# A change to a kernel

A Trainium2 kernel in raw Bass. Each change is traced through the code before it is run; then its result is given, and at the end why.

## The inputs

From the reference program:

~~~python
kernel_name = 'mk_seq_preln_d1_jaxref_r8_fae5c9'
_drawn_inputs = setup_inputs
def setup_inputs(seed: int=0):
    np.random.seed(seed)
    _w = jnp.asarray
    def _L0_attn_setup():
        import math
        import jax, jax.numpy as jnp
        import numpy as np
        B, T, D = (2, 256, 256)
        H = 16
        HD = D // H
        key = jax.random.key(seed)
        k1, k2, k3 = jax.random.split(key, 3)
        x = jax.random.normal(k1, (B, T, D), dtype=jnp.float32)
        w_attn = jax.random.normal(k2, (D, 3 * D), dtype=jnp.float32) * (1.0 / math.sqrt(D))
        w_proj = jax.random.normal(k3, (D, D), dtype=jnp.float32) * (1.0 / math.sqrt(D))
        return {'x': x, 'w_attn': w_attn, 'w_proj': w_proj}
    _L0_attn_in = _L0_attn_setup()
    def _L0_ffn_setup():
        import jax, jax.numpy as jnp
        import numpy as np
        from jax import lax
        H = 256
        I = 128
        E = 32
        K = 4
        SH_I = 256
        EPS = 1e-06
        def _rmsnorm(x, w, eps=EPS):
            var = jnp.mean(jnp.square(x.astype(jnp.float32)), axis=-1, keepdims=True)
            return (x * lax.rsqrt(var + eps)).astype(x.dtype) * w
        key = jax.random.key(seed)
        ks = jax.random.split(key, 8)
        s = lambda d: 1.0 / np.sqrt(d)
        return {'x': jax.random.normal(ks[0], (2, 256, H), jnp.float32), 'norm_w': jnp.ones((H,), jnp.float32), 'router_w': jax.random.normal(ks[1], (E, H), jnp.float32) * s(H), 'w1': jax.random.normal(ks[2], (E, H, 2 * I), jnp.float32) * s(H), 'w2': jax.random.normal(ks[3], (E, I, H), jnp.float32) * s(I), 'sg': jax.random.normal(ks[4], (H, SH_I), jnp.float32) * s(H), 'su': jax.random.normal(ks[5], (H, SH_I), jnp.float32) * s(H), 'sd': jax.random.normal(ks[6], (SH_I, H), jnp.float32) * s(SH_I)}
    _L0_ffn_in = _L0_ffn_setup()
    _d = {'L0_attn_x': _L0_attn_in['x'], 'L0_attn_w_attn': _L0_attn_in['w_attn'], 'L0_attn_w_proj': _L0_attn_in['w_proj'], 'L0_ffn_norm_w': _L0_ffn_in['norm_w'], 'L0_ffn_router_w': _L0_ffn_in['router_w'], 'L0_ffn_w1': _L0_ffn_in['w1'], 'L0_ffn_w2': _L0_ffn_in['w2'], 'L0_ffn_sg': _L0_ffn_in['sg'], 'L0_ffn_su': _L0_ffn_in['su'], 'L0_ffn_sd': _L0_ffn_in['sd']}
    _x0 = _d['L0_attn_x']
    _d['L0_attn_x'] = jax.random.normal(jax.random.fold_in(jax.random.key(seed), 1), (1, 1024, 256), dtype=_x0.dtype)
    del _x0
    return _d
def setup_inputs(seed=0):
    import zlib
    import numpy as np
    out = dict(_drawn_inputs(seed))
    spreads = {'L0_ffn_norm_w': (1.0, 0.2)}
    factors = {}
    for name, (base, spread) in spreads.items():
        noise = np.random.default_rng([zlib.crc32(name.encode()), seed]).standard_normal(out[name].shape)
        drawn = base * np.exp(spread * noise) if base else spread * noise
        out[name] = jnp.asarray(drawn.astype(out[name].dtype))
    for name, factor in factors.items():
        out[name] = (out[name] * factor).astype(out[name].dtype)
    return out
~~~

## The kernel

This version passes the check below. Parts that the changes do not touch are left out, as marked.

~~~python
from contextlib import ExitStack
import concourse.bass as bass
from concourse import mybir
F32 = mybir.dt.float32
F32R = mybir.dt.float32r
BF16 = mybir.dt.bfloat16
I32 = mybir.dt.int32
U32 = mybir.dt.uint32
ALU = mybir.AluOpType
ACT = mybir.ActivationFunctionType
X = mybir.AxisListType.X
P = 128
T, D = 1024, 256
TILES = T // P
DC = D // P
HEADS, HD = 16, 16
QK_SCALE = HD ** -0.5
PARTS = 6
ROWS = 2 + PARTS * HD
VW = HD + 1
EXPERTS, TOPK, INNER = 32, 4, 128
MAX_BLOCKS = (T * TOPK + EXPERTS * (P - 1)) // P
SLOTS = MAX_BLOCKS * P
RING = 4
P_RING = 4
EPS_LN, EPS_RMS = 1e-5, 1e-6
NEG = -1e30
def max_units():
    units, first, last = [], [], []
    for i in range(TILES):
        first.append(len(units))
        width = (i + 1) * P
        w0 = min(width, 512)
        per = 512 // w0
# ... lines 35 to 43 left out
def prob_units():
    units, first = [], []
    for i in range(TILES):
        first.append(len(units))
        per = 2 if i < 4 else 1
        for h in range(0, HEADS, per):
            units.append((i, list(range(h, h + per))))
    return units, first
def layer(nc, x, w_attn, w_proj, norm_w, router_w, w1, w2, sg, su, sd, out):
    A_UNITS, A_FIRST, A_LAST = max_units()
    B_UNITS, B_FIRST = prob_units()
    NB = len(B_UNITS)
    STEPS = NB + 8
# ... lines 57 to 88 left out
    order = [("max_turn", 0)] + [job for jobs in pe_at for job in jobs]
    turn = {job: n for n, job in enumerate(order)}
    ctx = ExitStack()
    with ctx:
        start = nc.sbuf_base + (-nc.sbuf_base) % 64
        end = nc.sbuf_usable_end
        cursor = [start]
        def sb(name, shape, dt, at=None):
            size = int(mybir.dt.size(dt))
            for n in shape[1:]:
                size *= n
            if at is None:
                at = cursor[0]
                cursor[0] += size + (-size) % 64
                assert cursor[0] <= end, (name, cursor[0], end)
            return nc.alloc_sbuf_tensor_at(name, shape, dt, offset=at)
        KB = 1024
        w1_at = cursor[0]
        w1_sb = sb("w1_sb", [P, EXPERTS * DC * D], F32)
        gathered = sb("gathered", [P, TILES * TOPK, D], F32, w1_at)
# ... lines 109 to 115 left out
        ys_sb = sb("ys_sb", [P, RING, D], F32, k_at)
        silu_sb = sb("silu_sb", [P, RING, P], F32, k_at + 4 * KB)
        xs_tok = sb("xs_tok", [P, RING, D], F32, k_at + 16 * KB)
        xs_feat = sb("xs_feat", [P, RING, DC, P], F32, k_at + 20 * KB)
# ... lines 120 to 126 left out
        base = x_sb
        feat_at = cursor[0]
        xn_feat = sb("xn_feat", [P, DC, T], F32)
        h_feat = sb("h_feat", [P, DC, T], F32, feat_at)
        st_at = cursor[0]
        qk_tok = sb("qk_tok", [P, 2, 2 * HEADS, ROWS], BF16)
        rest = sb("rest", [P, 2, 2 * HEADS, HD], F32)
        probs = sb("probs", [P, P_RING, T], F32, st_at)
        onehot = sb("onehot", [P, TILES, TOPK, EXPERTS], F32, st_at)
        slot_of = sb("slot_of", [P, TILES, TOPK, EXPERTS], F32, st_at + 4 * KB)
        below = sb("below", [1, MAX_BLOCKS, EXPERTS], F32, st_at + 8 * KB)
        wa_at = cursor[0]
        wa_sb = sb("wa_sb", [P, DC, 3 * D], F32)
        wp_sb = sb("wp_sb", [P, DC, D], F32)
        sg_sb = sb("sg_sb", [P, DC, D], F32)
        su_sb = sb("su_sb", [P, DC, D], F32)
        sd_sb = sb("sd_sb", [P, DC, D], F32)
        nw_sb = sb("nw_sb", [P, D], F32)
# ... lines 145 to 147 left out
        before_b = sb("before_b", [P, P], BF16)
        ones_b = sb("ones_b", [P, P], BF16)
        future_b = sb("future_b", [P, P], BF16)
        router_sb = sb("router_sb", [EXPERTS, D], F32)
        router_feat = sb("router_feat", [P, DC, EXPERTS], F32)
        powers = sb("powers", [P, 16], F32)
        iota_e = sb("iota_e", [P, EXPERTS], F32)
        iota_b = sb("iota_b", [1, MAX_BLOCKS], F32)
        stats = sb("stats", [P, TILES, 6], F32)
        mean_var = sb("mean_var", [P, TILES, 2], F32)
        var_eps = sb("var_eps", [P, TILES], F32)
        rstd = sb("rstd", [P, TILES], F32)
        row_max = sb("row_max", [P, 2, TILES, HEADS], F32)
        neg_max = sb("neg_max", [HEADS, 2, 2, P], BF16)
# ... lines 162 to 182 left out
        nblk_end = sb("nblk_end", [P, EXPERTS], F32)
        nblk_start = sb("nblk_start", [P, EXPERTS], F32)
        slot_te = sb("slot_te", [P, TILES, EXPERTS], F32, wa_at + KB)
        slot_f = sb("slot_f", [P, TILES * TOPK], F32, wa_at + 5 * KB + 384)
        slot_i = sb("slot_i", [P, TILES * TOPK], I32)
        expert_f = sb("expert_f", [1, MAX_BLOCKS], F32, wa_at + 5 * KB + 512)
        w1_off = sb("w1_off", [1, MAX_BLOCKS], I32)
        w2_off = sb("w2_off", [1, MAX_BLOCKS], I32)
        xs_dram = nc.dram_tensor("xs_dram", [SLOTS, D], F32).ap()
        ys_dram = nc.dram_tensor("ys_dram", [SLOTS, D], F32).ap()
        ps = ctx.enter_context(nc.psum_tensor("ps", [P, 8, 512], F32))
        def sem(name):
            return ctx.enter_context(nc.semaphore(name))
        x_loaded = [sem(f"x_loaded{n}") for n in range(4)]
        wa_loaded, wp_loaded, router_loaded = sem("wa_loaded"), sem("wp_loaded"), sem("router_loaded")
        nw_loaded, shared_loaded = sem("nw_loaded"), sem("shared_loaded")
        w1_loaded, w2_loaded, xs_cleared = sem("w1_loaded"), sem("w2_loaded"), sem("xs_cleared")
# ... lines 200 to 211 left out
        scored, exped, masked, summed = sem("scored"), sem("exped"), sem("masked"), sem("summed")
        sums_cleared, o_copied = sem("sums_cleared"), sem("o_copied")
        misc_made, misc_used = sem("misc_made"), sem("misc_used")
        var_ready, rstd2_ready, h_ready = sem("var_ready"), sem("rstd2_ready"), sem("h_ready")
        base_ready, top_ready, top_exped = sem("base_ready"), sem("top_ready"), sem("top_exped")
        chosen_ready, ranked, slots_ready = sem("chosen_ready"), sem("ranked"), sem("slots_ready")
        offsets_ready = sem("offsets_ready")
        shared_up, shared_silu, shared_ready = sem("shared_up"), sem("shared_silu"), sem("shared_ready")
        shared_down, shared_added = sem("shared_down"), sem("shared_added")
        scattered = sem("scattered")
        xs_loaded = [sem(f"xs_loaded{r}") for r in range(RING)]
        ys_stored = [sem(f"ys_stored{r}") for r in range(RING)]
        xs_turned, xs_ready, gate_up = sem("xs_turned"), sem("xs_ready"), sem("gate_up")
        silu_ready, act_ready, act_turned = sem("silu_ready"), sem("act_ready"), sem("act_turned")
        act_feat_ready, down, ys_ready = sem("act_feat_ready"), sem("down"), sem("ys_ready")
        row_gathered = [sem(f"row_gathered{t}") for t in range(TILES)]
        combined, stored = sem("combined"), sem("stored")
        x_d = x.rearrange("a (t p) d -> p (a t) d", p=P)
        out_d = out.rearrange("a (t p) d -> p (a t) d", p=P)
        def part(j, heads, n, count=1, step=1):
            v = qk_tok[:, j % 2, heads, 2:ROWS].rearrange("p h (s d) -> p h s d", s=PARTS)
            return v[:, :, n:n + (count - 1) * step + 1:step, :]
        queries, keys = slice(0, HEADS), slice(HEADS, 2 * HEADS)
        def over_blocks(engine, step):
            head = 2 * RING - 1
            turns = (MAX_BLOCKS - RING - head) // RING
            for b in range(head):
                step(b, b, b % RING, b // RING)
            with engine.Fori(0, turns) as it:
                for n in range(head, head + RING):
                    step(it * RING + n, n, n % RING, it + n // RING)
            for b in range(head + turns * RING, MAX_BLOCKS + 2):
                step(b, b, b % RING, b // RING)
        block = ctx.enter_context(nc.Block())
        @block.sync
        def _(sp):
            for n in range(4):
                sp.dma_start(x_sb[:, 2 * n:2 * n + 2, :], x_d[:, 2 * n:2 * n + 2, :]).then_inc(x_loaded[n], 16)
            sp.dma_start(router_sb[:, :], router_w).then_inc(router_loaded, 16)
            sp.dma_start(wa_sb[:, :, :], w_attn.rearrange("(c p) n -> p c n", p=P)).then_inc(wa_loaded, 16)
            sp.dma_start(wp_sb[:, :, :], w_proj.rearrange("(c p) n -> p c n", p=P)).then_inc(wp_loaded, 16)
            sp.dma_start(nw_sb[:, :], norm_w.rearrange("(a n) -> a n", a=1).broadcast_to([P, D])).then_inc(nw_loaded, 16)
            for dst, src in ((sg_sb, sg), (su_sb, su), (sd_sb, sd)):
                sp.dma_start(dst[:, :, :], src.rearrange("(c p) n -> p c n", p=P)).then_inc(shared_loaded, 16)
            sp.wait_ge(zeros_ready, 1)
            sp.dma_start(xs_dram.rearrange("(b p) d -> p b d", p=P),
                         zeros[:, :].unsqueeze(1).broadcast_to([P, MAX_BLOCKS, D])).then_inc(xs_cleared, 16)
            w1_v = w1_sb[:, :].rearrange("p (e c n) -> p e c n", e=EXPERTS, c=DC)
            for c in range(DC):
                sp.dma_start(w1_v[:, :, c, :], w1[:, c * P:(c + 1) * P, :].rearrange("e p n -> p e n")).then_inc(w1_loaded, 16)
            for i in range(TILES):
                sp.wait_ge(misc_used, turn["max_turn", i] + 1)
                sp.wait_ge(rows_scored, A_LAST[i] + 1)
                for part in range(2):
                    sp.dma_start(q_stack[part:part + 1, :, i * P:(i + 1) * P],
                                 neg_max[:, i % 2, part, :]).then_inc(max_placed[i % 2], 16)
            sp.wait_ge(summed, NB)
            sp.dma_start(w2_sb[:, :].rearrange("p (e n) -> p e n", e=EXPERTS),
                         w2.rearrange("e p n -> p e n")).then_inc(w2_loaded, 16)
            def load(b, r):
                sp.dma_start(xs_tok[:, r, :], xs_dram[bass.ts(b, P), :]).then_inc(xs_loaded[r], 16)
            sp.wait_ge(scattered, 16 * TILES * TOPK)
            for b in range(RING):
                load(b, b)
            def step(b, n, r, q):
                if n + RING < MAX_BLOCKS:
                    sp.wait_ge(xs_turned, b + 1)
                    load(b + RING, r)
                if n >= 2:
                    r2 = (r - 2) % RING
                    sp.wait_ge(ys_ready, b - 1)
                    sp.dma_start(ys_dram[bass.ts(b - 2, P), :], ys_sb[:, r2, :]).then_inc(ys_stored[r2], 16)
            over_blocks(sp, step)
            for t in range(TILES):
                sp.wait_ge(combined, t + 1)
                sp.dma_start(out_d[:, t, :], base[:, t, :]).then_inc(stored, 16)
            sp.wait_ge(stored, 16 * TILES)
        @block.gpsimd
        def _(pool):
            steps = [0]
            def link(ins):
                steps[0] += 1
                ins.then_inc(pool_step, 1)
                pool.wait_ge(pool_step, steps[0])
# ... lines 296 to 301 left out
            pool.tensor_copy(ident_b[:, :], ident[:, :])
            link(pool.memset(future_b[:, :], 0.0))
            pool.affine_select(out=future_b[:, :], in_=future_b[:, :], compare_op=ALU.is_ge, fill=NEG, base=0,
                               pattern=[[-1, P]], channel_multiplier=1)
            pool.affine_select(out=before_b[:, :], in_=ones_b[:, :], compare_op=ALU.is_gt, fill=0.0, base=0,
                               pattern=[[1, P]], channel_multiplier=-1)
            pool.iota(iota_e[:, :], [[1, EXPERTS]], base=0, channel_multiplier=0, allow_small_or_imprecise_dtypes=True)
            link(pool.iota(iota_b[:, :], [[1, MAX_BLOCKS]], base=0, channel_multiplier=0,
                           allow_small_or_imprecise_dtypes=True))
            pool.memset(v_ext[:, :, :, HD:VW], 1.0).then_inc(consts, 1)
            for g in range(2):
                pool.wait_ge(stats_ready, g + 1)
                pool.tensor_tensor(rstd[:, 4 * g:4 * g + 4], var_eps[:, 4 * g:4 * g + 4], powers[:, 0:4],
                                   ALU.pow).then_inc(rstd_ready, 1)
            both = slice(0, 2 * HEADS)
            for j in range(TILES):
                pool.wait_ge(rest_ready, 2 * (j + 1))
                pool.tensor_copy(part(j, both, 4), rest[:, j % 2, :, :].unsqueeze(2)).then_inc(b_ready, 1)
                pool.wait_ge(b_ready, j + 1)
                pool.tensor_copy(part(j, queries, 3), part(j, queries, 4))
                pool.tensor_copy(part(j, keys, 2), part(j, keys, 4)).then_inc(copies_ready, 1)
            def mask(u):
                i, heads = B_UNITS[u]
                pool.wait_ge(exped, u + 1)
                v = probs[:, u % P_RING, :].rearrange("p (a q) -> p a q", a=2 if len(heads) == 2 else 1)
                v = v[:, :, i * P:(i + 1) * P]
                pool.affine_select(out=v, in_=v, compare_op=ALU.is_ge, fill=0.0, base=0,
                                   pattern=[[0, len(heads)], [1, P]], channel_multiplier=-1).then_inc(masked, 1)
            for u in range(STEPS):
                if u < NB:
                    mask(u)
                for _, i in pool_at[u]:
# ... lines 334 to 339 left out
                    pool.wait_ge(h_ready, i + 1)
                    pool.tensor_tensor(base[:, i, :], x_sb[:, i, :], ln2[:, :], ALU.add).then_inc(base_ready, 1)
                    if i + 1 < TILES:
                        pool.wait_ge(base_ready, i + 1)
            pool.wait_ge(slots_ready, 1)
            pool.wait_ge(xs_cleared, 16)
            for n in range(TILES * TOPK):
                pool.indirect_dma_start(xs_dram, bass.IndirectOffsetOnAxis(slot_i[:, n:n + 1], 0),
                                        h_tok[:, n // TOPK, :], None).then_inc(scattered, 16)
            for r in range(RING):
                pool.wait_ge(ys_stored[r], 16 * len(range(r, MAX_BLOCKS, RING)))
            for n in range(TILES * TOPK):
                pool.indirect_dma_start(gathered[:, n, :], None, ys_dram,
                                        bass.IndirectOffsetOnAxis(slot_i[:, n:n + 1], 0)).then_inc(row_gathered[n // TOPK], 16)
        @block.tensor
        def _(pe):
            pe.wait_ge(consts, 1)
            pe.wait_ge(router_loaded, 16)
            for c in range(DC):
                last = pe.transpose(ps[:, 7, c * EXPERTS:(c + 1) * EXPERTS], router_sb[:, c * P:(c + 1) * P],
                                    ident[0:EXPERTS, 0:EXPERTS])
            last.then_inc(router_turned, 1)
            def turn_xn(j):
                pe.wait_ge(xn_ready, j + 1)
                if j >= 2:
                    pe.wait_ge(xn_feat_ready, j - 1)
                for c in range(DC):
                    last = pe.transpose(ps[:, j % 2, c * P:(c + 1) * P], xn[:, j, c * P:(c + 1) * P], ident[:, :])
                last.then_inc(xn_turned, 1)
# ... lines 369 to 381 left out
            def stack(j):
                pe.wait_ge(copies_ready, j + 1)
                pe.wait_ge(c_ready, 2 * (j + 1))
                for g in range(4):
                    n = 2 * j + g // 2
                    if n:
                        pe.wait_ge(stack_ready[g % 2], n)
                    bank = ps[0:ROWS, 6 + g % 2, :].bitcast(BF16)
                    for h in range(8):
                        last = pe.transpose(bank[:, h * P:(h + 1) * P], qk_tok[:, j % 2, 8 * g + h, :], ident_b[:, :])
                    last.then_inc(stacked[g % 2], 1)
# ... lines 393 to 406 left out
            def score_rows(a):
                i, heads, k0, kw, part, diagonal = A_UNITS[a]
                if a >= 2:
                    pe.wait_ge(row_maxed, a - 1)
                for n, h in enumerate(heads):
                    last = pe.matmul(ps[:, a % 2, n * kw:(n + 1) * kw], q_stack[0:ROWS, h, i * P:(i + 1) * P],
                                     k_stack[0:ROWS, h, k0:k0 + kw], start=True, stop=not diagonal)
                    if diagonal:
                        last = pe.matmul(ps[:, a % 2, (n + 1) * kw - P:(n + 1) * kw], ident_b[:, :], future_b[:, :],
                                         start=False, stop=True)
                last.then_inc(rows_scored, 1)
            def turn_max(i):
                if i >= 4:
                    pe.wait_ge(max_joined, i - 3)
                else:
                    pe.wait_ge(row_maxed, A_LAST[i] + 1)
                return pe.transpose(ps[0:HEADS, 7, 0:P], row_max[:, 0, i, :], ident[:, :])
# ... lines 424 to 498 left out
            pe.wait_ge(shared_loaded, 48)
            pe.wait_ge(row_maxed, len(A_UNITS))
            pe.wait_ge(exped, NB)
            pe.wait_ge(misc_used, len(order))
            def up(n):
                chunk, inner = n // 2, n % 2
                bank = 2 * (n % 3)
                if n >= 3:
                    pe.wait_ge(shared_ready, n - 2)
                for w, b in ((sg_sb, bank), (su_sb, bank + 1)):
                    for c in range(DC):
                        last = pe.matmul(ps[:, b, :], w[:, c, inner * P:(inner + 1) * P],
                                         h_feat[:, c, chunk * 512:(chunk + 1) * 512], start=(c == 0), stop=(c == DC - 1))
                last.then_inc(shared_up, 1)
# ... lines 513 to 527 left out
            for t in range(TILES):
                if t % 4 == 0:
                    pe.wait_ge(shared_ready, 2 * (t // 4) + 2)
                if t >= 2:
                    pe.wait_ge(shared_added, t - 1)
                for c in range(2):
                    last = pe.matmul(ps[:, 6 + t % 2, 0:D], shared_act[:, c, t * P:(t + 1) * P],
                                     sd_sb[:, c, :], start=(c == 0), stop=(c == 1))
                last.then_inc(shared_down, 1)
            pe.wait_ge(w1_loaded, 16 * DC)
            pe.wait_ge(w2_loaded, 16)
            pe.wait_ge(offsets_ready, 1)
            pe.wait_ge(shared_ready, 4)
            def turn_x(b, n, r, q):
                pe.wait_ge(xs_loaded[r], 16 * q + 16)
                for c in range(DC):
                    last = pe.transpose(ps[:, 2 + n % 2, c * P:(c + 1) * P], xs_tok[:, r, c * P:(c + 1) * P], ident[:, :])
                last.then_inc(xs_turned, 1)
            def step(b, n, r, q):
                if n < MAX_BLOCKS:
                    at = pe.value_load(w1_off[0:1, bass.ds(b, 1)], min_val=0, max_val=(EXPERTS - 1) * DC * D)
                    pe.wait_ge(xs_ready, b + 1)
                    for c in range(DC):
                        last = pe.matmul(ps[:, n % 2, 0:D], xs_feat[:, r, c, :], w1_sb[:, bass.ds(at + c * D, D)],
                                         start=(c == 0), stop=(c == DC - 1))
                    last.then_inc(gate_up, 1)
                if 1 <= n <= MAX_BLOCKS:
                    pe.wait_ge(act_ready, b)
                    pe.transpose(ps[:, 4 + (n - 1) % 2, 0:P], act_sb[:, (r - 1) % RING, :], ident[:, :]).then_inc(act_turned, 1)
                if n + 1 < MAX_BLOCKS:
                    turn_x(b + 1, n + 1, (r + 1) % RING, q + int(r == RING - 1))
                if n >= 2:
                    at = pe.value_load(w2_off[0:1, bass.ds(b - 2, 1)], min_val=0, max_val=(EXPERTS - 1) * D)
                    pe.wait_ge(act_feat_ready, b - 1)
                    pe.matmul(ps[:, 6 + n % 2, 0:D], act_feat[:, (r - 2) % RING, :], w2_sb[:, bass.ds(at, D)],
                              start=True, stop=True).then_inc(down, 1)
            turn_x(0, 0, 0, 0)
            over_blocks(pe, step)
        @block.scalar
        def _(act):
            act.wait_ge(router_turned, 1)
            act.activation(router_feat[:, :, :].rearrange("p c e -> p (c e)"), ps[:, 7, 0:DC * EXPERTS],
                           ACT.Copy).then_inc(router_ready, 1)
            def turn_xn_copy(j):
                act.wait_ge(xn_turned, j + 1)
                act.activation(xn_feat[:, :, j * P:(j + 1) * P],
                               ps[:, j % 2, 0:D].rearrange("p (c q) -> p c q", c=DC), ACT.Copy).then_inc(xn_feat_ready, 1)
            turn_xn_copy(0)
            for j in range(TILES + 1):
                if j + 1 < TILES:
                    turn_xn_copy(j + 1)
                if j < TILES:
                    act.wait_ge(qk_made, j + 1)
                    if j == 0:
                        act.wait_ge(stack_consts, 1)
                    if j >= 2:
                        act.wait_ge(stacked[1], 2 * (j - 1))
                    for heads, first, step, scale in ((queries, 0, 1, QK_SCALE), (keys, 1, 2, 1.0)):
                        act.activation(part(j, heads, first, 3, step),
                                       ps[:, 2 + j % 2, heads.start * HD:heads.stop * HD].rearrange(
                                           "p (h d) -> p h d", d=HD).unsqueeze(2).broadcast_to([P, HEADS, 3, HD]),
                                       ACT.Copy, scale=scale).then_inc(a_ready, 1)
                if j:
                    for g, dst in enumerate((q_stack, k_stack)):
                        act.wait_ge(stacked[0], 2 * (j - 1) + g + 1)
                        act.activation(dst[0:ROWS, 0:8, (j - 1) * P:j * P],
                                       ps[0:ROWS, 6, :].bitcast(BF16).rearrange("p (h q) -> p h q", h=8),
                                       ACT.Copy).then_inc(stack_ready[0], 1)
            def exp(u):
                i, heads = B_UNITS[u]
                act.wait_ge(scored, u + 1)
                if u >= P_RING:
                    act.wait_ge(summed, u - P_RING + 1)
                bank = 2 + 2 * (u % 2)
                if len(heads) == 2:
# ... lines 603 to 609 left out
            def job(what, i):
                act.wait_ge(misc_made, turn[what.replace("copy", "turn"), i] + 1)
                dst = y_feat[:, :, :] if what == "y_copy" else h_feat[:, :, i * P:(i + 1) * P]
                act.activation(dst, ps[:, 7, 0:D].rearrange("p (c q) -> p c q", c=DC), ACT.Copy).then_inc(misc_used, 1)
            for u in range(STEPS):
                for i in act_first[u]:
                    act.wait_ge(summed, B_FIRST[i + 1] if i + 1 < TILES else NB)
                    if i:
                        act.wait_ge(misc_made, turn["o_turn", i - 1] + 1)
                    act.activation(o_sb[:, :, :].rearrange("p g q -> p (g q)"), ps[:, 6, :], ACT.Copy).then_inc(o_copied, 1)
                if u < NB:
                    exp(u)
                for what, i in act_at[u]:
                    job(what, i)
            act.wait_ge(top_ready, TILES)
            act.activation(top_e[:, :, :], top_d[:, :, :], ACT.Exp).then_inc(top_exped, 1)
            act.wait_ge(summed, NB)
            for n in range(4):
                chunk, inner = n // 2, n % 2
                act.wait_ge(shared_up, n + 1)
                act.activation(shared_sig[:, inner, chunk * 512:(chunk + 1) * 512], ps[:, 2 * (n % 3), :],
                               ACT.Silu).then_inc(shared_silu, 1)
            def step(b, n, r, q):
                if n < MAX_BLOCKS:
                    act.wait_ge(gate_up, b + 1)
                    act.activation(silu_sb[:, r, :], ps[:, n % 2, 0:P], ACT.Silu).then_inc(silu_ready, 1)
                if n + 1 < MAX_BLOCKS:
                    turn_x_copy(b + 1, n + 1, (r + 1) % RING)
            def turn_x_copy(b, n, r):
                act.wait_ge(xs_turned, b + 1)
                act.activation(xs_feat[:, r, :, :].rearrange("p c q -> p (c q)"), ps[:, 2 + n % 2, 0:D],
                               ACT.Copy).then_inc(xs_ready, 1)
            turn_x_copy(0, 0, 0)
            over_blocks(act, step)
        @block.vector
        def _(dve):
            steps = [0]
            def link(ins):
                steps[0] += 1
                ins.then_inc(dve_step, 1)
                dve.wait_ge(dve_step, steps[0])
            def note(ins):
                steps[0] += 1
                ins.then_inc(dve_step, 1)
            note(dve.memset(qk_tok[:, :, 0:HEADS, 0:2], 0.0))
            dve.memset(qk_tok[:, :, HEADS:2 * HEADS, 0:2], 1.0).then_inc(stack_consts, 1)
            for g in range(2):
# ... lines 657 to 663 left out
                dve.tensor_scalar(var_eps[:, 4 * g:4 * g + 4], mean_var[:, 4 * g:4 * g + 4, 1], EPS_LN, None,
                                  ALU.add).then_inc(stats_ready, 1)
            def normalise(j):
                dve.wait_ge(rstd_ready, j // 4 + 1)
                dve.tensor_scalar(xn[:, j, :], x_sb[:, j, :], mean_var[:, j, 0:1], rstd[:, j:j + 1],
                                  ALU.subtract, ALU.mult).then_inc(xn_ready, 1)
            normalise(0)
            normalise(1)
            for j in range(TILES + 1):
                if j + 2 < TILES:
                    normalise(j + 2)
                if j < TILES:
# ... lines 676 to 678 left out
                    for heads, scale in ((queries, QK_SCALE), (keys, 1.0)):
                        dve.scalar_tensor_tensor(out=rest[:, j % 2, heads, :],
                                                 in0=ps[:, 2 + j % 2, heads.start * HD:heads.stop * HD].rearrange(
                                                     "p (h d) -> p h d", d=HD), scalar=scale,
                                                 in1=qk_tok[:, j % 2, heads, 2 + HD:2 + 2 * HD],
                                                 op0=ALU.mult, op1=ALU.subtract).then_inc(rest_ready, 1)
                    dve.wait_ge(v_made, j + 1)
                    if j == 0:
# ... lines 687 to 705 left out
            def maximum(a):
                i, heads, k0, kw, part, _ = A_UNITS[a]
                dve.wait_ge(rows_scored, a + 1)
                dve.tensor_reduce(row_max[:, part, i, heads[0]:heads[-1] + 1],
                                  ps[:, a % 2, 0:len(heads) * kw].rearrange("p (h k) -> p h k", h=len(heads)),
                                  X, ALU.max).then_inc(row_maxed, 1)
            def job(what, i):
# ... lines 713 to 724 left out
                elif what == "norm":
# ... lines 726 to 730 left out
                    dve.tensor_tensor(y_tok[:, :].rearrange("p (h d) -> p h d", h=HEADS), sums[:, :, 0:HD],
                                      denom[:, :].unsqueeze(2).broadcast_to([P, HEADS, HD]), ALU.mult).then_inc(misc_used, 1)
                elif what == "residual":
                    dve.wait_ge(misc_made, turn["proj", i] + 1)
# ... lines 735 to 744 left out
                    dve.scalar_tensor_tensor(out=var_args[:, i % 2, 1:2], in0=var_args[:, i % 2, 0:1], scalar=EPS_RMS,
                                             in1=var, op0=ALU.mult, op1=ALU.add).then_inc(var_ready, 1)
                elif what == "h":
                    dve.wait_ge(rstd2_ready, i + 1)
                    link(dve.tensor_scalar(h_raw[:, :], x_sb[:, i, :], mean_var2[:, i % 2, 0:1], rstd2[:, i % 2, 1:2],
                                           ALU.subtract, ALU.mult))
                    if i == 0:
                        dve.wait_ge(nw_loaded, 16)
                    dve.tensor_tensor(h_tok[:, i, :], h_raw[:, :], nw_sb[:, :], ALU.mult).then_inc(h_ready, 1)
                    dve.wait_ge(h_ready, i + 1)
                elif what == "top":
# ... lines 756 to 771 left out
                    for a in a_at[u]:
                        maximum(a)
            dve.wait_ge(dve_step, steps[0])
            link(dve.tensor_copy(idx_f[:, :, :], top_i[:, :, 0:TOPK]))
            onehot_v = onehot[:, :, :, :].rearrange("p t k e -> p (t k) e")
            dve.wait_ge(summed, NB)
            link(dve.tensor_tensor(onehot_v, iota_e[:, :].unsqueeze(1).broadcast_to([P, TILES * TOPK, EXPERTS]),
                                   idx_f[:, :, :].rearrange("p t k -> p (t k)").unsqueeze(2).broadcast_to(
                                       [P, TILES * TOPK, EXPERTS]), ALU.is_equal))
            with nc.allow_low_precision(reason="a token chooses an expert once or not: 0 or 1"):
                dve.tensor_reduce(chosen[:, :, :], onehot[:, :, :, :].rearrange("p t k e -> p t e k"),
                                  X, ALU.add).then_inc(chosen_ready, 1)
            dve.wait_ge(ranked, 1)
            counts = ps[:, 6, 256:256 + EXPERTS]
# ... lines 786 to 796 left out
            link(dve.tensor_reduce(slot_f[:, :], slot_of[:, :, :, :].rearrange("p t k e -> p (t k) e"), X, ALU.add))
            dve.tensor_copy(slot_i[:, :], slot_f[:, :]).then_inc(slots_ready, 1)
            def shared(n):
                chunk, inner = n // 2, n % 2
                cols = slice(chunk * 512, (chunk + 1) * 512)
                dve.wait_ge(shared_silu, n + 1)
                dve.tensor_tensor(shared_act[:, inner, cols], shared_sig[:, inner, cols], ps[:, 2 * (n % 3) + 1, :],
                                  ALU.mult).then_inc(shared_ready, 1)
            shared(0)
            dve.wait_ge(base_ready, TILES)
            link(dve.tensor_tensor(below[:, :, :], nblk_end[0:1, :].unsqueeze(1).broadcast_to([1, MAX_BLOCKS, EXPERTS]),
                                   iota_b[:, :].unsqueeze(2).broadcast_to([1, MAX_BLOCKS, EXPERTS]), ALU.is_le))
            link(dve.tensor_reduce(expert_f[:, :], below[:, :, :], X, ALU.add))
            note(dve.tensor_scalar(w1_off[:, :], expert_f[:, :], float(EXPERTS - 1), float(DC * D), ALU.min, ALU.mult))
            dve.tensor_scalar(w2_off[:, :], expert_f[:, :], float(EXPERTS - 1), float(D), ALU.min,
                              ALU.mult).then_inc(offsets_ready, 1)
            for n in range(1, 4):
                shared(n)
            dve.wait_ge(top_exped, 1)
            link(dve.tensor_reduce(top_sum[:, :], top_e[:, :, :], X, ALU.add))
            link(dve.reciprocal(top_sum[:, :], top_sum[:, :]))
            note(dve.tensor_tensor(top_w[:, :, :], top_e[:, :, :],
                                   top_sum[:, :].unsqueeze(2).broadcast_to([P, TILES, TOPK]), ALU.mult))
            for t in range(TILES):
                dve.wait_ge(shared_down, t + 1)
                dve.wait_ge(base_ready, t + 1)
                dve.tensor_tensor(base[:, t, :], base[:, t, :], ps[:, 6 + t % 2, 0:D],
                                  ALU.add).then_inc(shared_added, 1)
            def step(b, n, r, q):
                if 1 <= n <= MAX_BLOCKS:
                    dve.wait_ge(act_turned, b)
                    dve.tensor_copy(act_feat[:, (r - 1) % RING, :], ps[:, 4 + (n - 1) % 2, 0:P]).then_inc(act_feat_ready, 1)
                if n < MAX_BLOCKS:
                    dve.wait_ge(silu_ready, b + 1)
                    dve.tensor_tensor(act_sb[:, r, :], silu_sb[:, r, :], ps[:, n % 2, P:2 * P], ALU.mult).then_inc(act_ready, 1)
                if n >= 2:
                    r2 = (r - 2) % RING
                    dve.wait_ge(down, b - 1)
                    if n - 2 >= RING:
                        dve.wait_ge(ys_stored[r2], 16 * (q if r >= 2 else q - 1))
                    dve.tensor_copy(ys_sb[:, r2, :], ps[:, 6 + n % 2, 0:D]).then_inc(ys_ready, 1)
            over_blocks(dve, step)
            for t in range(TILES):
                dve.wait_ge(row_gathered[t], 16 * TOPK)
                for k in range(TOPK):
                    ins = dve.scalar_tensor_tensor(out=base[:, t, :], in0=gathered[:, TOPK * t + k, :],
                                                   scalar=top_w[:, t, k:k + 1], in1=base[:, t, :],
                                                   op0=ALU.mult, op1=ALU.add)
                    if k < TOPK - 1:
                        link(ins)
                    else:
                        ins.then_inc(combined, 1)
_INS = ["L0_attn_x", "L0_attn_w_attn", "L0_attn_w_proj", "L0_ffn_norm_w", "L0_ffn_router_w", "L0_ffn_w1",
        "L0_ffn_w2", "L0_ffn_sg", "L0_ffn_su", "L0_ffn_sd"]
def kernel(**inputs):
# ... lines 852 to 857 left out
    for name in _INS:
        a = _np.ascontiguousarray(inputs[name])
        arrays[f"in_{name}"] = a
        args.append(nc.dram_tensor(f"in_{name}", a.shape, _mybir.dt.from_np(a.dtype), kind="ExternalInput").ap())
    args.append(nc.dram_tensor("out_x", (1, T, D), F32, kind="ExternalOutput").ap())
# ... lines 863 to 866 left out
~~~

## The check

Each version is built for the chip and then run in the instruction-level simulator with its race detector on. The run must end, and the outputs must be finite and agree with the reference within bounds. A version can fail by a data race, a semaphore race, a deadlock, NaN or inf, wrong values, a read of memory that it has not written, or a refusal by the build. The simulator fills memory that was never written with NaN and refuses most reads of bytes that still belong to an earlier tile.

## Change 1, to the kernel above

~~~diff
--- before.py
+++ after.py
@@ -22,6 +22,7 @@
 MAX_BLOCKS = (T * TOPK + EXPERTS * (P - 1)) // P
 SLOTS = MAX_BLOCKS * P
 RING = 4
+OFF_PAD = 5
 P_RING = 4
 EPS_LN, EPS_RMS = 1e-5, 1e-6
 NEG = -1e30
@@ -135,6 +136,9 @@
         onehot = sb("onehot", [P, TILES, TOPK, EXPERTS], F32, st_at)
         slot_of = sb("slot_of", [P, TILES, TOPK, EXPERTS], F32, st_at + 4 * KB)
         below = sb("below", [1, MAX_BLOCKS, EXPERTS], F32, st_at + 8 * KB)
+        pos_onehot = sb("pos_onehot", [P, TILES * TOPK, P], BF16, st_at)
+        block_onehot = sb("block_onehot", [P, TILES * TOPK, MAX_BLOCKS], BF16, st_at + 8 * KB)
+        block_row = sb("block_row", [P, 2, TILES * TOPK, MAX_BLOCKS], BF16, feat_at)
         wa_at = cursor[0]
         wa_sb = sb("wa_sb", [P, DC, 3 * D], F32)
         wp_sb = sb("wp_sb", [P, DC, D], F32)
@@ -151,8 +155,11 @@
         router_sb = sb("router_sb", [EXPERTS, D], F32)
         router_feat = sb("router_feat", [P, DC, EXPERTS], F32)
         powers = sb("powers", [P, 16], F32)
-        iota_e = sb("iota_e", [P, EXPERTS], F32)
-        iota_b = sb("iota_b", [1, MAX_BLOCKS], F32)
+        iota_row = sb("iota_row", [P, P], F32)
+        iota_e, iota_b = iota_row[:, 0:EXPERTS], iota_row[0:1, 0:MAX_BLOCKS]
+        partition = sb("partition", [P, 1], F32)
+        spare_row = sb("spare_row", [P, 1], F32)
+        row_base = sb("row_base", [P, TILES * TOPK], F32)
         stats = sb("stats", [P, TILES, 6], F32)
         mean_var = sb("mean_var", [P, TILES, 2], F32)
         var_eps = sb("var_eps", [P, TILES], F32)
@@ -186,10 +193,14 @@
         slot_f = sb("slot_f", [P, TILES * TOPK], F32, wa_at + 5 * KB + 384)
         slot_i = sb("slot_i", [P, TILES * TOPK], I32)
         expert_f = sb("expert_f", [1, MAX_BLOCKS], F32, wa_at + 5 * KB + 512)
-        w1_off = sb("w1_off", [1, MAX_BLOCKS], I32)
-        w2_off = sb("w2_off", [1, MAX_BLOCKS], I32)
+        w_off = sb("w_off", [1, OFF_PAD + MAX_BLOCKS + RING], I32)
+        place = sb("place", [P, 2, TILES * TOPK], I32)
+        place_f = sb("place_f", [P, 2, TILES * TOPK], F32)
+        unused = sb("unused", [P, MAX_BLOCKS], F32)
+        row_i = sb("row_i", [P, MAX_BLOCKS], I32)
+        row_now = sb("row_now", [P, RING], I32)
         xs_dram = nc.dram_tensor("xs_dram", [SLOTS, D], F32).ap()
-        ys_dram = nc.dram_tensor("ys_dram", [SLOTS, D], F32).ap()
+        pair_dram = nc.dram_tensor("pair_dram", [T * TOPK + P, D], F32).ap()
         ps = ctx.enter_context(nc.psum_tensor("ps", [P, 8, 512], F32))
         def sem(name):
             return ctx.enter_context(nc.semaphore(name))
@@ -215,7 +226,8 @@
         var_ready, rstd2_ready, h_ready = sem("var_ready"), sem("rstd2_ready"), sem("h_ready")
         base_ready, top_ready, top_exped = sem("base_ready"), sem("top_ready"), sem("top_exped")
         chosen_ready, ranked, slots_ready = sem("chosen_ready"), sem("ranked"), sem("slots_ready")
-        offsets_ready = sem("offsets_ready")
+        offsets_ready, places_ready, places_scaled = sem("offsets_ready"), sem("places_ready"), sem("places_scaled")
+        rows_found, rows_ready, row_picked = sem("rows_found"), sem("rows_ready"), sem("row_picked")
         shared_up, shared_silu, shared_ready = sem("shared_up"), sem("shared_silu"), sem("shared_ready")
         shared_down, shared_added = sem("shared_down"), sem("shared_added")
         scattered = sem("scattered")
@@ -256,9 +268,9 @@
             sp.wait_ge(zeros_ready, 1)
             sp.dma_start(xs_dram.rearrange("(b p) d -> p b d", p=P),
                          zeros[:, :].unsqueeze(1).broadcast_to([P, MAX_BLOCKS, D])).then_inc(xs_cleared, 16)
-            w1_v = w1_sb[:, :].rearrange("p (e c n) -> p e c n", e=EXPERTS, c=DC)
+            w1_v = w1_sb[:, :].rearrange("p (c e n) -> p c e n", e=EXPERTS, c=DC)
             for c in range(DC):
-                sp.dma_start(w1_v[:, :, c, :], w1[:, c * P:(c + 1) * P, :].rearrange("e p n -> p e n")).then_inc(w1_loaded, 16)
+                sp.dma_start(w1_v[:, c, :, :], w1[:, c * P:(c + 1) * P, :].rearrange("e p n -> p e n")).then_inc(w1_loaded, 16)
             for i in range(TILES):
                 sp.wait_ge(misc_used, turn["max_turn", i] + 1)
                 sp.wait_ge(rows_scored, A_LAST[i] + 1)
@@ -277,11 +289,13 @@
                 if n + RING < MAX_BLOCKS:
                     sp.wait_ge(xs_turned, b + 1)
                     load(b + RING, r)
-                if n >= 2:
-                    r2 = (r - 2) % RING
-                    sp.wait_ge(ys_ready, b - 1)
-                    sp.dma_start(ys_dram[bass.ts(b - 2, P), :], ys_sb[:, r2, :]).then_inc(ys_stored[r2], 16)
             over_blocks(sp, step)
+            for r in range(RING):
+                sp.wait_ge(ys_stored[r], 16 * len(range(r, MAX_BLOCKS, RING)))
+            for t in range(TILES):
+                sp.dma_start(gathered[:, TOPK * t:TOPK * (t + 1), :],
+                             pair_dram[TOPK * t * P:TOPK * (t + 1) * P, :].rearrange("(k p) d -> p k d", p=P)
+                             ).then_inc(row_gathered[t], 16)
             for t in range(TILES):
                 sp.wait_ge(combined, t + 1)
                 sp.dma_start(out_d[:, t, :], base[:, t, :]).then_inc(stored, 16)
@@ -305,8 +319,11 @@
                                pattern=[[-1, P]], channel_multiplier=1)
             pool.affine_select(out=before_b[:, :], in_=ones_b[:, :], compare_op=ALU.is_gt, fill=0.0, base=0,
                                pattern=[[1, P]], channel_multiplier=-1)
-            pool.iota(iota_e[:, :], [[1, EXPERTS]], base=0, channel_multiplier=0, allow_small_or_imprecise_dtypes=True)
-            link(pool.iota(iota_b[:, :], [[1, MAX_BLOCKS]], base=0, channel_multiplier=0,
+            pool.iota(iota_row[:, :], [[1, P]], base=0, channel_multiplier=0, allow_small_or_imprecise_dtypes=True)
+            pool.iota(partition[:, :], [[0, 1]], base=0, channel_multiplier=1, allow_small_or_imprecise_dtypes=True)
+            pool.iota(spare_row[:, :], [[0, 1]], base=T * TOPK + P, channel_multiplier=1,
+                      allow_small_or_imprecise_dtypes=True)
+            link(pool.iota(row_base[:, :], [[P, TILES * TOPK]], base=P, channel_multiplier=0,
                            allow_small_or_imprecise_dtypes=True))
             pool.memset(v_ext[:, :, :, HD:VW], 1.0).then_inc(consts, 1)
             for g in range(2):
@@ -346,11 +363,16 @@
             for n in range(TILES * TOPK):
                 pool.indirect_dma_start(xs_dram, bass.IndirectOffsetOnAxis(slot_i[:, n:n + 1], 0),
                                         h_tok[:, n // TOPK, :], None).then_inc(scattered, 16)
-            for r in range(RING):
-                pool.wait_ge(ys_stored[r], 16 * len(range(r, MAX_BLOCKS, RING)))
-            for n in range(TILES * TOPK):
-                pool.indirect_dma_start(gathered[:, n, :], None, ys_dram,
-                                        bass.IndirectOffsetOnAxis(slot_i[:, n:n + 1], 0)).then_inc(row_gathered[n // TOPK], 16)
+            pool.wait_ge(rows_ready, 1)
+            def step(b, n, r, q):
+                if n >= 2:
+                    r2 = (r - 2) % RING
+                    pool.wait_ge(ys_ready, b - 1)
+                    pool.tensor_copy(row_now[:, r2:r2 + 1], row_i[:, bass.ds(b - 2, 1)]).then_inc(row_picked, 1)
+                    pool.wait_ge(row_picked, b - 1)
+                    pool.indirect_dma_start(pair_dram, bass.IndirectOffsetOnAxis(row_now[:, r2:r2 + 1], 0),
+                                            ys_sb[:, r2, :], None).then_inc(ys_stored[r2], 16)
+            over_blocks(pool, step)
         @block.tensor
         def _(pe):
             pe.wait_ge(consts, 1)
@@ -534,6 +556,15 @@
                     last = pe.matmul(ps[:, 6 + t % 2, 0:D], shared_act[:, c, t * P:(t + 1) * P],
                                      sd_sb[:, c, :], start=(c == 0), stop=(c == 1))
                 last.then_inc(shared_down, 1)
+            table = ps[:, 4, 0:MAX_BLOCKS]
+            pe.wait_ge(shared_ready, 4)
+            pe.wait_ge(places_ready, 3)
+            pe.wait_ge(places_scaled, 1)
+            for n in range(TILES * TOPK):
+                for half in range(2):
+                    last = pe.matmul(table, pos_onehot[:, n, :], block_row[:, half, n, :], start=(n + half == 0),
+                                     stop=(n + half == TILES * TOPK))
+            last.then_inc(rows_found, 1)
             pe.wait_ge(w1_loaded, 16 * DC)
             pe.wait_ge(w2_loaded, 16)
             pe.wait_ge(offsets_ready, 1)
@@ -543,12 +574,20 @@
                 for c in range(DC):
                     last = pe.transpose(ps[:, 2 + n % 2, c * P:(c + 1) * P], xs_tok[:, r, c * P:(c + 1) * P], ident[:, :])
                 last.then_inc(xs_turned, 1)
+            offsets = [pe.alloc_register(f"offset{n}") for n in range(2 * RING)]
+            def group(b):
+                pe.load(offsets, w_off[0:1, bass.ds(b - RING + OFF_PAD, 2 * RING)])
+            def offset(back):
+                return pe.snap(offsets[RING + back], min_val=0, max_val=(EXPERTS - 1) * D)
             def step(b, n, r, q):
+                g = (r - (RING - 1)) % RING
+                if g == 0:
+                    group(b)
                 if n < MAX_BLOCKS:
-                    at = pe.value_load(w1_off[0:1, bass.ds(b, 1)], min_val=0, max_val=(EXPERTS - 1) * DC * D)
+                    at = offset(g)
                     pe.wait_ge(xs_ready, b + 1)
                     for c in range(DC):
-                        last = pe.matmul(ps[:, n % 2, 0:D], xs_feat[:, r, c, :], w1_sb[:, bass.ds(at + c * D, D)],
+                        last = pe.matmul(ps[:, n % 2, 0:D], xs_feat[:, r, c, :], w1_sb[:, bass.ds(at + c * EXPERTS * D, D)],
                                          start=(c == 0), stop=(c == DC - 1))
                     last.then_inc(gate_up, 1)
                 if 1 <= n <= MAX_BLOCKS:
@@ -557,11 +596,12 @@
                 if n + 1 < MAX_BLOCKS:
                     turn_x(b + 1, n + 1, (r + 1) % RING, q + int(r == RING - 1))
                 if n >= 2:
-                    at = pe.value_load(w2_off[0:1, bass.ds(b - 2, 1)], min_val=0, max_val=(EXPERTS - 1) * D)
+                    at = offset(g - 2)
                     pe.wait_ge(act_feat_ready, b - 1)
                     pe.matmul(ps[:, 6 + n % 2, 0:D], act_feat[:, (r - 2) % RING, :], w2_sb[:, bass.ds(at, D)],
                               start=True, stop=True).then_inc(down, 1)
             turn_x(0, 0, 0, 0)
+            group(-1)
             over_blocks(pe, step)
         @block.scalar
         def _(act):
@@ -629,6 +669,8 @@
                 act.wait_ge(shared_up, n + 1)
                 act.activation(shared_sig[:, inner, chunk * 512:(chunk + 1) * 512], ps[:, 2 * (n % 3), :],
                                ACT.Silu).then_inc(shared_silu, 1)
+            act.wait_ge(places_ready, 2)
+            act.activation(block_row[:, 1, :, :], block_onehot[:, :, :], ACT.Copy, scale=partition[:, 0:1]).then_inc(places_scaled, 1)
             def step(b, n, r, q):
                 if n < MAX_BLOCKS:
                     act.wait_ge(gate_up, b + 1)
@@ -775,7 +817,7 @@
             link(dve.tensor_copy(idx_f[:, :, :], top_i[:, :, 0:TOPK]))
             onehot_v = onehot[:, :, :, :].rearrange("p t k e -> p (t k) e")
             dve.wait_ge(summed, NB)
-            link(dve.tensor_tensor(onehot_v, iota_e[:, :].unsqueeze(1).broadcast_to([P, TILES * TOPK, EXPERTS]),
+            link(dve.tensor_tensor(onehot_v, iota_e.unsqueeze(1).broadcast_to([P, TILES * TOPK, EXPERTS]),
                                    idx_f[:, :, :].rearrange("p t k -> p (t k)").unsqueeze(2).broadcast_to(
                                        [P, TILES * TOPK, EXPERTS]), ALU.is_equal))
             with nc.allow_low_precision(reason="a token chooses an expert once or not: 0 or 1"):
@@ -805,13 +847,29 @@
             shared(0)
             dve.wait_ge(base_ready, TILES)
             link(dve.tensor_tensor(below[:, :, :], nblk_end[0:1, :].unsqueeze(1).broadcast_to([1, MAX_BLOCKS, EXPERTS]),
-                                   iota_b[:, :].unsqueeze(2).broadcast_to([1, MAX_BLOCKS, EXPERTS]), ALU.is_le))
+                                   iota_b.unsqueeze(2).broadcast_to([1, MAX_BLOCKS, EXPERTS]), ALU.is_le))
             link(dve.tensor_reduce(expert_f[:, :], below[:, :, :], X, ALU.add))
-            note(dve.tensor_scalar(w1_off[:, :], expert_f[:, :], float(EXPERTS - 1), float(DC * D), ALU.min, ALU.mult))
-            dve.tensor_scalar(w2_off[:, :], expert_f[:, :], float(EXPERTS - 1), float(D), ALU.min,
+            link(dve.memset(w_off[:, :], 0))
+            dve.tensor_scalar(w_off[:, OFF_PAD:OFF_PAD + MAX_BLOCKS], expert_f[:, :], float(EXPERTS - 1), float(D), ALU.min,
                               ALU.mult).then_inc(offsets_ready, 1)
-            for n in range(1, 4):
-                shared(n)
+            shared(1)
+            link(dve.tensor_scalar(place[:, 0, :], slot_i[:, :], P - 1, None, ALU.bitwise_and))
+            link(dve.tensor_scalar(place[:, 1, :], slot_i[:, :], 7, None, ALU.arith_shift_right))
+            link(dve.tensor_copy(place_f[:, :, :], place[:, :, :]))
+            pairs = TILES * TOPK
+            dve.tensor_tensor(pos_onehot[:, :, :], iota_row[:, :].unsqueeze(1).broadcast_to([P, pairs, P]),
+                              place_f[:, 0, :].unsqueeze(2).broadcast_to([P, pairs, P]),
+                              ALU.is_equal).then_inc(places_ready, 1)
+            shared(2)
+            dve.tensor_tensor(block_onehot[:, :, :],
+                              iota_row[:, 0:MAX_BLOCKS].unsqueeze(1).broadcast_to([P, pairs, MAX_BLOCKS]),
+                              place_f[:, 1, :].unsqueeze(2).broadcast_to([P, pairs, MAX_BLOCKS]),
+                              ALU.is_equal).then_inc(places_ready, 1)
+            shared(3)
+            dve.wait_ge(places_ready, 2)
+            dve.tensor_tensor(block_row[:, 0, :, :], block_onehot[:, :, :],
+                              row_base[:, :].unsqueeze(2).broadcast_to([P, pairs, MAX_BLOCKS]),
+                              ALU.mult).then_inc(places_ready, 1)
             dve.wait_ge(top_exped, 1)
             link(dve.tensor_reduce(top_sum[:, :], top_e[:, :, :], X, ALU.add))
             link(dve.reciprocal(top_sum[:, :], top_sum[:, :]))
@@ -822,6 +880,11 @@
                 dve.wait_ge(base_ready, t + 1)
                 dve.tensor_tensor(base[:, t, :], base[:, t, :], ps[:, 6 + t % 2, 0:D],
                                   ALU.add).then_inc(shared_added, 1)
+            dve.wait_ge(rows_found, 1)
+            table = ps[:, 4, 0:MAX_BLOCKS]
+            link(dve.tensor_scalar(unused[:, :], table, float(P), spare_row[:, 0:1], ALU.is_lt, ALU.mult))
+            dve.scalar_tensor_tensor(out=row_i[:, :], in0=table, scalar=-float(P), in1=unused[:, :],
+                                     op0=ALU.add, op1=ALU.add).then_inc(rows_ready, 1)
             def step(b, n, r, q):
                 if 1 <= n <= MAX_BLOCKS:
                     dve.wait_ge(act_turned, b)
@@ -837,7 +900,7 @@
                     dve.tensor_copy(ys_sb[:, r2, :], ps[:, 6 + n % 2, 0:D]).then_inc(ys_ready, 1)
             over_blocks(dve, step)
             for t in range(TILES):
-                dve.wait_ge(row_gathered[t], 16 * TOPK)
+                dve.wait_ge(row_gathered[t], 16)
                 for k in range(TOPK):
                     ins = dve.scalar_tensor_tensor(out=base[:, t, :], in0=gathered[:, TOPK * t + k, :],
                                                    scalar=top_w[:, t, k:k + 1], in1=base[:, t, :],
~~~

### Trace

1. Hunks in order.
- `OFF_PAD = 5` is added.
- `pos_onehot`, `block_onehot` and `block_row` are overlaid on `st_at` and `feat_at`.
- One `iota_row` replaces `iota_e` and `iota_b`; `partition`, `spare_row` and `row_base` are new.
- `w_off` replaces two offset rows; `place`, `place_f`, `unused`, `row_i` and `row_now` are new; `pair_dram` replaces `ys_dram`.
- Five semaphores are added.
- SP loads w1 in c-major layout, drops the ys stores, and gathers with plain DMAs.
- Pool gains iotas and scatters ys inside `over_blocks`.
- PE gains a table matmul in bank 4 and grouped register loads.
- ACT scales `block_row[:, 1]`.
- DVE builds the one-hots and `row_i`, and waits for 16 per tile.

2. Sizes. `MAX_BLOCKS` = (4096 + 4064)//128 = 63. `pos_onehot` takes 32·128·2 = 8192 bytes at `st_at`, over `onehot` and `slot_of`, and ends where `block_onehot` (4032 bytes) starts over `below`. `block_row` is 2·32·63·2 = 8064 bytes, inside the 8192 bytes of `h_feat`. New rows grow SBUF by about 1.3 KiB; the total cannot be formed because allocations are left out.

3. Are the overlaid bytes still being read? `slot_of` is last read by `link(dve.tensor_reduce(slot_f...` and `below` by `link(dve.tensor_reduce(expert_f...`. Both precede the new writes, with waits. `probs` ended at `dve.wait_ge(summed, NB)`. `h_feat` is read by `up(n)`: ACT writes half 1 only after `act.wait_ge(shared_up, 4)`, and DVE writes half 0 after `shared(3)`, which follows `shared_silu` 4. All four `up` groups are then complete.

4. DVE reads `slot_i` without waiting for `slots_ready`. Is that a stale read? The Trainium skill warns that back-to-back Vector instructions need a semaphore. Between them stand several `link` instructions, whose waits confirm completion of later instructions on this strict-FIFO engine. That covers the earlier copy. `place`, `place_f` and `w_off` are linked likewise, and `block_onehot` is read back after `dve.wait_ge(places_ready, 2)`.

5. Arithmetic of the table. With slot s of pair (p, n), `place` holds s & 127 and s >> 7, integer operations on int32. `row_base` is 128 + 128n, at most 4096, a multiple of 128 and exact in bf16; `partition` is at most 127 and exact. So table[pos, block] = 128 + 128n + p, summed exactly in fp32. `start` holds only at n=0, half=0; `stop` needs n+half = 32, met only at n=31, half=1. A used entry gives row 128n + p. An empty one gives 0 − 128 + 4224 + p = 4096 + p, inside the 4224 rows.

6. Does the gather use the same row order? `"(k p) d -> p k d"` over rows 512t to 512t+511 puts 128(4t+k)+p at `gathered[p, 4t+k]`. All 4096 used rows are written once, so no unwritten DRAM is read.

7. Bank 4. `up(2)` used banks 4 and 5; `pe.wait_ge(shared_ready, 4)` precedes the table matmul. DVE reads the table after `rows_found`. PE next writes bank 4 at n=1 after `act_ready` 1, which DVE raises after its `row_i` instruction. No PE write meets the table reads.

8. Deadlock? DVE raises `places_ready` 2 before `shared(3)`. ACT has issued all four Silus before waiting for it. PE does all `shared_down` work before waiting for `places_ready` 3, and DVE reaches `shared_added` before waiting for `rows_found`. No cycle is seen.

9. Registers. `group(b)` loads from index b+1, that is blocks b−4 to b+3; `offsets[4+back]` is block b+back. `group(-1)` starts at 0; b=0 has r=0, g=1, giving block 0. At b=2, g=3, `offset(1)` gives block 0. The loop runs n=7..10 for 13 turns, reloading at n=7 (r=3, g=0). At b=7, `offset(-2)` gives block 5. The last load, b=63, covers 64..71 of 72 elements. Padding comes from the memset. `offsets_ready` is waited for before `group(-1)`. Each use snaps the register after the load.

10. w1 layout. Column c·8192 + e·256 is what `"p (c e n) -> p c e n"` loads; the greatest end is 7936 + 8192 + 256 = 16384, in range.

11. Pool loop. At b=2: wait `ys_ready` 1, copy `row_i[:, 0]` to slot 0, wait `row_picked` 1, scatter. A middle trip b=20: block 18, slot 2, waits 19. Last b=64: block 62, index in range. Can `row_now` be overwritten under a scatter still using it? The rewrite for block m waits for `ys_ready` m+1. DVE raised that after `ys_stored[r2]` for block m−4, so it closes. The semaphore per slot has only one DMA in flight.

12. Removed waits. SP now waits for all `ys_stored` before loading `gathered` over `w1_sb`. Stores follow `ys_ready`, then `down`, and the w1 matmuls precede that on PE. `row_gathered[t]` gets one increment of 16, matching the new wait.

13. Unused rows: can two scatters write one DRAM row unordered? Within a DMA 4096+p is unique per partition. Across blocks, two partly empty blocks, or the empty tail, both name row 4096+p. Pool waits for nothing of block m before scattering block m+1; only m−3 and earlier blocks are ordered. The Trainium skill says DMAs on one queue are not ordered in their writes. So the spare rows have an unordered write pair, though nothing reads them and any winner leaves the result unchanged. Whether the detector compares indirect destinations row by row or lets one queue's scatters stand is not printed. The 32 unordered scatters to `xs_dram` have disjoint rows and do not settle it.

14. Operand legality: DVE reads one PSUM tensor per instruction, Pool touches only SBUF, and matmul operands are both bf16. The new iotas precede `consts`, and the ACT and DVE reads come much later through PE and other waits.

15. Weighing. Values, counts, overlays and slot reuse close. The riskiest new access is the scatter to `pair_dram`: its ring reuse is closed by DVE's `ys_stored[r2]` wait, while its spare rows carry a harmless but unordered overlap that could be reported as a data race. A pass is the somewhat likelier forecast, with a data race as the main alternative.

Verdict before the run: it passes the check (chance of passing: 64 in 100).

### Result

The version failed with a data race.

~~~text
RaceCondition: Single-core race (core 0)
WRITE(pair_dram) without proper synchronization with prior op WRITE(pair_dram) that updates ys_stored0 to 16, but this WRITE only waited on ys_stored0 >= 0. Both are SDMA packets (numbered per (queue, engine) ring, over the whole run, in the order their producers registered them): prior is packet #32 on SWDGE queue 0 (qPoolDynamic) engine 15; current is packet #34 on SWDGE queue 0 (qPoolDynamic) engine 15: same ring (engine 15), but no packet from #32 up to (not including) #34 carries DMB or WB, and a bit on the later packet itself orders nothing before it. Remedy: DMB or WB on the earlier pac [cut]
Prior Instruction I-717 :  PL DMACopy out=[dt.float32@pair_dram_set:[[256, 4224], [1, 256]]] in=[dt.float32@ys_sb_56_set:[[1024, 128], [1, 256]], dt.int32@row_now_134_set:[[4, 128], [1, 1]], R[Pool_last_index_715]] queue=qPoolDynamic mode=Copy oob_is_err=True cce_op=AluOpType.bypass single_packet=False ant_dge_precooked=False  update:S[ys_stored0]+=16
Current Instruction I-729 :  PL DMACopy out=[dt.float32@pair_dram_set:[[256, 4224], [1, 256]]] in=[dt.float32@ys_sb_56_set+512:[[1024, 128], [1, 256]], dt.int32@row_now_134_set+2:[[4, 128], [1, 1]], R[Pool_last_index_727]] queue=qPoolDynamic mode=Copy oob_is_err=True cce_op=AluOpType.bypass single_packet=False ant_dge_precooked=False  update:S[ys_stored2]+=16
~~~

## Trying a fix

Step 13 found it: block 0's scatter (packet #32, `ys_stored0`) and block 2's (packet #34, source +512) share spare rows on engine 15's ring. The message is cut at its remedy. Each block needs its own spare rows; this also removes every other block pair's overlap without serialising scatters.

~~~diff
--- before.py
+++ after.py
@@ -159,5 +159,4 @@
         iota_e, iota_b = iota_row[:, 0:EXPERTS], iota_row[0:1, 0:MAX_BLOCKS]
         partition = sb("partition", [P, 1], F32)
-        spare_row = sb("spare_row", [P, 1], F32)
         row_base = sb("row_base", [P, TILES * TOPK], F32)
         stats = sb("stats", [P, TILES, 6], F32)
@@ -201,5 +200,5 @@
         row_now = sb("row_now", [P, RING], I32)
         xs_dram = nc.dram_tensor("xs_dram", [SLOTS, D], F32).ap()
-        pair_dram = nc.dram_tensor("pair_dram", [T * TOPK + P, D], F32).ap()
+        pair_dram = nc.dram_tensor("pair_dram", [T * TOPK + SLOTS, D], F32).ap()
         ps = ctx.enter_context(nc.psum_tensor("ps", [P, 8, 512], F32))
         def sem(name):
@@ -322,5 +321,5 @@
             pool.iota(iota_row[:, :], [[1, P]], base=0, channel_multiplier=0, allow_small_or_imprecise_dtypes=True)
             pool.iota(partition[:, :], [[0, 1]], base=0, channel_multiplier=1, allow_small_or_imprecise_dtypes=True)
-            pool.iota(spare_row[:, :], [[0, 1]], base=T * TOPK + P, channel_multiplier=1,
+            pool.iota(unused[:, :], [[P, MAX_BLOCKS]], base=T * TOPK + P, channel_multiplier=1,
                       allow_small_or_imprecise_dtypes=True)
             link(pool.iota(row_base[:, :], [[P, TILES * TOPK]], base=P, channel_multiplier=0,
@@ -883,5 +882,6 @@
             dve.wait_ge(rows_found, 1)
             table = ps[:, 4, 0:MAX_BLOCKS]
-            link(dve.tensor_scalar(unused[:, :], table, float(P), spare_row[:, 0:1], ALU.is_lt, ALU.mult))
+            link(dve.scalar_tensor_tensor(out=unused[:, :], in0=table, scalar=float(P), in1=unused[:, :],
+                                          op0=ALU.is_lt, op1=ALU.mult))
             dve.scalar_tensor_tensor(out=row_i[:, :], in0=table, scalar=-float(P), in1=unused[:, :],
                                      op0=ALU.add, op1=ALU.add).then_inc(rows_ready, 1)
~~~

An empty entry of block b now becomes 4096 + 128b + p, at most 12159 of 12160 rows, exact in fp32, so no two scatters name one row. Reusing `unused` in place drops a 64-byte SBUF row. The risks are a detector that ignores actual rows, which the accepted `xs_dram` scatters make unlikely, and a later fault in the gather or grouped registers that the race hid. A pass is likely. Chance of passing: 85 in 100.

The patched version passed the check.

The run confirms that rows of its own for each block end the reported race and that nothing further fails the check; the patched version was not run on a chip. The patch cures the fault: no wait is added, so the scatters keep their overlap and the change stays whole. It gives up 7936 more rows of `pair_dram`. Waiting in Pool's `step` for the previous block's `ys_stored` would be another place, but would serialise the scatters. No run tested the in-place use of `unused` alone.

## Why change 1 failed

The rule that decides: being in one ring does not by itself order a later write behind an earlier write; here neither a barrier nor a wait on the earlier DMA's semaphore stands between the two. The message applies it, and the Trainium skill agrees that DMAs on one engine and queue are not ordered. Before the change, `ys_dram[bass.ts(b - 2, P), :]` gave each block its own rows.

A chip's output would not suffer from this pair: the gathers stop at row 4095, so only the checker objects (not run).

The trace in hindsight. Step 13 saw the fault: "the spare rows have an unordered write pair". It then left the detector's view open, and step 15 forecast a pass because the overlap was "harmless". That harmlessness would excuse it was assumed. The check names a data race as a failure and states no exception for bytes that nothing reads.

The overlap could also have been shown to be certain. The 63 blocks make 8064 writes, 4096 of them pairs, so 3968 fall on 128 spare rows and at least 31 on some row. Blocks kept four apart could supply at most 16 of the 63, so two writes to that row lie within three blocks.

Step 13's question whether one queue's scatters stand was answerable in part: the skill's rule that one queue does not order writes was already cited there. Steps 2 and 5 to 11 recount correctly: 1280 bytes of growth, w1 end 16384, 13 loop turns and the last offset window 64 to 71. The patched version passed, so the race hid no second fault that this check reports.

To carry over. When indirect scatters from several DMAs send padding to shared dump rows, count how many writes reach one row and which waits separate them. An unordered pair on rows that nothing reads still fails this check as a data race.
